# A change to a kernel

A Trainium2 kernel in raw Bass. Each change is traced through the code before it is run; then its result is given, and at the end why.

## The inputs

From the reference program:

~~~python
kernel_name = 'mk_seq_postln_d2_jaxref_r4_2c34e3'
~~~

The reference program's inputs, by name, type and shape:

~~~text
L0_attn_X: float32 [4, 1024, 256]
L0_attn_W_Q: float32 [8, 256, 32]
L0_attn_W_K: float32 [8, 256, 32]
L0_attn_W_V: float32 [8, 256, 32]
L0_attn_W_G: float32 [256, 256]
L0_attn_W_O: float32 [256, 256]
L0_attn_gn_weight: float32 [256]
L0_attn_gn_bias: float32 [256]
L0_ffn_w1_w: float32 [1024, 256]
L0_ffn_w1_s: float32 [1024]
L0_ffn_w2_w: float32 [1024, 256]
L0_ffn_w2_s: float32 [1024]
L0_ffn_h1_w: float32 [1024, 1024]
L0_ffn_h1_s: float32 [1024]
L0_ffn_h2_w: float32 [1024, 1024]
L0_ffn_h2_s: float32 [1024]
L0_ffn_w3_w: float32 [256, 1024]
L0_ffn_w3_s: float32 [256]
L1_attn_W_k: float32 [256, 256]
L1_attn_W_v: float32 [256, 256]
L1_attn_W_q: float32 [256, 256]
L1_ffn_W_r: float32 [256, 256]
L1_ffn_W_k: float32 [256, 256]
L1_ffn_W_v: float32 [256, 256]
L1_ffn_mu_r: float32 [256]
L1_ffn_mu_k: float32 [256]
~~~

## The kernel

This version passes the check below. Parts that the changes do not touch are left out, as marked.

~~~python
from contextlib import ExitStack
import concourse.bass as bass
from concourse import mybir
F32 = mybir.dt.float32
F32R = mybir.dt.float32r
I32 = mybir.dt.int32
ALU = mybir.AluOpType
ACT = mybir.ActivationFunctionType
AX_X = mybir.AxisListType.X
P = 128
BATCH, LENGTH, DIM = 4, 1024, 256
HEADS, HEAD = 8, 32
GROUPS, PER_GROUP = 2, 4
CHUNKS = LENGTH // P
KD = DIM // P
HID = 1024
KH = HID // P
NB, BS = 32, 8
HALF = NB // 2
TOK = BATCH * P
EPS = 1e-5
COL_W1, COL_W2 = 0, KD * HID
# ... lines 23 to 25 left out
FFN_COLS = COL_W3 + KH * DIM
RING = 4
LOOKS = 6
LOOK_STEP = 3752
LOOK_COLS = FFN_COLS - (LOOKS - 1) * LOOK_STEP
class Steps:
    def __init__(self, eng, sem, per_chunk):
        self.eng, self.sem, self.per_chunk = eng, sem, per_chunk
    def begin(self, c):
        self.c, self.k = c, 0
    def done(self, ins):
        ins.then_inc(self.sem, 1)
        self.k += 1
    def wait(self):
        self.eng.wait_ge(self.sem, self.c * self.per_chunk + self.k)
    def end(self):
        assert self.k == self.per_chunk, (self.k, self.per_chunk)
def build(nc, xT_d, x_d, rope_d, causal_d, ident_d, decay_d, wa_d, wo_d, gnw_d, gnb_d,
# ... lines 44 to 46 left out
    def sb(ctx, name, shape, dtype=F32):
        return ctx.enter_context(nc.sbuf_tensor(name, shape, dtype))
    def sem(ctx, name):
        return ctx.enter_context(nc.semaphore(name))
    with top:
        bank = [top.enter_context(nc.psum_tensor(f"bank{n}", [P, 512], F32)) for n in range(8)]
# ... lines 53 to 103 left out
        with ExitStack() as ctx:
# ... lines 105 to 169 left out
            N_GN = 7
            N_CONST = 7
# ... lines 172 to 185 left out
                def loads(c):
                    sp.wait_ge(proj_done, c * BATCH)
                    sp.dma_start(xT[:], xT_d[:, :, :, bass.ts(c, P)]).then_inc(xT_in, 16)
                    sp.wait_ge(rope_done, c * BATCH)
                    sp.dma_start(rope[:], rope_d[bass.ds(c, 1)].rearrange("o p a d -> (o p) a d")).then_inc(rope_in, 16)
                def loads_late(c):
                    sp.wait_ge(r1_done, c * 2)
                    sp.dma_start(xtok[:], x_rows(c)).then_inc(xtok_in, 16)
                    sp.wait_ge(ln1_done, c)
                    sp.dma_start(x1_rows(c - 1), r1[:]).then_inc(x1_out, 16)
                def x_rows(c):
                    return x_view[:, bass.ds(c, 1)].rearrange("p o b d -> p (o b) d")
                def x1_rows(c):
                    return x1_d[bass.ds(c, 1)].rearrange("o p b d -> (o p) b d")
# ... lines 200 to 205 left out
                def look_at(c):
                    if not isinstance(c, int):
                        sp.wait_ge(low_added, c - 1)
                    sp.dma_start(look[:], ffn_d[:, bass.ds((c - 1) * LOOK_STEP, LOOK_COLS)]).then_inc(look_in, 16)
# ... lines 210 to 226 left out
            def _(pe):
                pe.wait_ge(const_in, 16 * N_CONST)
                def project(c, b):
# ... lines 230 to 240 left out
                    ins.then_inc(proj_done, 1)
                def turn(c, b, first):
                    pe.wait_ge(rope_done, c * BATCH + b + 1)
                    if not first and b >= 2:
                        pe.wait_ge(r1_done, c * 2 + b - 3)
                    for t in range(4):
                        ins = nc.tensor.transpose(bank[4 + b][:, t * P:t * P + P],
                                                  qk[:, b, t * P:t * P + P], ident[:])
                    ins.then_inc(t_done, 1)
# ... lines 250 to 296 left out
                def body(c, last=False):
                    scores(c, 0)
                    if not last:
                        project(c + 1, 0)
                    outputs(c, 0)
                    outputs(c, 1)
                    scores(c, 1)
                    if not last:
                        project(c + 1, 1)
                    outputs(c, 2)
                    outputs(c, 3)
                    if not last:
                        project(c + 1, 2)
                        project(c + 1, 3)
                    out_product(c)
                    if not last:
                        for b in range(BATCH):
                            turn(c + 1, b, False)
# ... lines 315 to 324 left out
            def _(act):
                def value_gate(c, b, parity, first):
                    act.wait_ge(proj_done, c * BATCH + b + 1)
                    if not first:
                        act.wait_ge(y_done, (c - 1) * BATCH + b + 1)
                    nc.scalar.copy(v[:, b, :], bank[1][:, 0:DIM]).then_inc(v_done, 1)
                    nc.scalar.activation(gate[:, parity, b, :], bank[1][:, DIM:2 * DIM], ACT.Tanh,
                                         scale=0.5).then_inc(tanh_done, 1)
                def square(c, b):
                    act.wait_ge(centre_done, c * BATCH + b + 1)
                    nc.scalar.activation(ysq[:, b, :], y[:, b, :], ACT.Square).then_inc(ysq_done, 1)
                def z_transposed(c):
                    for k in range(KD):
                        act.wait_ge(zt_ps, c * 2 + k + 1)
                        nc.scalar.copy(zT[:, k, :], bank[4 + k][:]).then_inc(zT_done, 1)
                def turned_out(c):
                    for b in range(BATCH):
                        act.wait_ge(t_done, c * BATCH + b + 1)
                        nc.scalar.copy(qkT[:, b, :, :], bank[4 + b][:].rearrange("p (t n) -> p t n", t=4)
                                       ).then_inc(qkT_done, 1)
                def add_low_bits(c):
                    act.wait_ge(low_bits, c)
                    nc.scalar.activation(look[:], look[:].bitcast(I32), ACT.Copy,
                                         accum_out=low_sum[:, bass.ds(c, 1)]).then_inc(low_added, 1)
                def body(c, parity, last=False):
                    nxt = 1 - parity
                    if not last:
                        value_gate(c + 1, 0, nxt, False)
                    square(c, 0)
                    square(c, 1)
                    if not last:
                        value_gate(c + 1, 1, nxt, False)
                    square(c, 2)
                    square(c, 3)
                    if not last:
                        value_gate(c + 1, 2, nxt, False)
                        value_gate(c + 1, 3, nxt, False)
                    z_transposed(c)
                    if not last:
                        turned_out(c + 1)
                    if not (isinstance(c, int)):
                        add_low_bits(c)
# ... lines 367 to 378 left out
                def body(c):
                    pool.wait_ge(gn_ve, c + 1)
                    nc.gpsimd.tensor_tensor(rgn[:].rearrange("p b h -> p (b h)"), var[:].rearrange("p b h -> p (b h)"),
                                            inv_pow[:, 0:BATCH * HEADS], ALU.pow).then_inc(gn_rstd, 1)
                    pool.wait_ge(ve1, c + 1)
                    nc.gpsimd.tensor_tensor(rstd1[:], mv1[:, :, 1], inv_pow[:, 0:BATCH], ALU.pow).then_inc(rs1, 1)
# ... lines 385 to 390 left out
            def _(dve):
# ... lines 392 to 394 left out
                steps = Steps(dve, gn_steps, N_GN)
                def rotate(c, b, parity, first):
                    if b == 0:
                        dve.wait_ge(rope_in, (c + 1) * 16)
# ... lines 399 to 413 left out
                def masked(c, r):
                    dve.wait_ge(scores_done, c * 2 + r + 1)
                    for j in range(PER_GROUP):
                        nc.vector.tensor_tensor(
                            probs[:, j, :, :, :].rearrange("p b g n -> p (b g) n"),
                            bank[4 + j][:].rearrange("p (x n) -> p x n", n=P),
                            causal[:].unsqueeze(1).broadcast_to([P, 4, P]), ALU.mult).then_inc(probs_done, 1)
# ... lines 421 to 436 left out
                def variance(c):
                    dve.wait_ge(ysq_done, c * BATCH + BATCH)
                    vflat = var[:].rearrange("p b h -> p (b h)")
                    steps.done(nc.vector.tensor_reduce(vflat, ysq[:].rearrange("p b (h e) -> p (b h) e", e=HEAD),
                                                       AX_X, ALU.add))
                    steps.wait()
                    nc.vector.tensor_scalar(vflat, vflat, 1.0 / HEAD, EPS, ALU.mult, ALU.add).then_inc(gn_ve, 1)
                def gated(c, parity):
# ... lines 445 to 456 left out
                    nc.vector.scalar_tensor_tensor(out=y[:].rearrange("p b d -> p (b d)"),
                                                   in0=gate[:, parity, :, :].rearrange("p b d -> p (b d)"), scalar=0.5,
                                                   in1=y[:].rearrange("p b d -> p (b d)"), op0=ALU.mult,
                                                   op1=ALU.mult).then_inc(z_done, 1)
                def residual(c, first):
                    dve.wait_ge(xtok_in, (c + 1) * 16)
                    if not first:
# ... lines 464 to 471 left out
                    steps.end()
                def body(c, parity, first=False, last=False):
                    steps.begin(c)
                    masked(c, 0)
                    if not last:
                        rotate(c + 1, 0, 1 - parity, False)
                    collect(c, 0)
                    collect(c, 1)
                    masked(c, 1)
                    if not last:
                        rotate(c + 1, 1, 1 - parity, False)
                    collect(c, 2)
                    collect(c, 3)
                    variance(c)
                    if not last:
                        rotate(c + 1, 2, 1 - parity, False)
                    gated(c, parity)
                    if not last:
                        rotate(c + 1, 3, 1 - parity, False)
                    if not isinstance(c, int):
                        dve.wait_ge(look_in, c * 16)
                        w = look[:].bitcast(I32)
                        nc.vector.tensor_scalar(w, w, 0xFFF, None, ALU.bitwise_and).then_inc(low_bits, 1)
                    residual(c, first)
# ... lines 496 to 507 left out
        def shared(ctx):
            t = {}
            for name, shape in (
                    ("x1in", [P, BATCH, DIM]),
                    ("x1res", [P, BATCH, DIM]),
                    ("wide_a", [P, KD, TOK]),
                    ("wide_b", [P, KD, TOK]),
                    ("x2", [P, BATCH, DIM]),
                    ("x2res", [P, BATCH, DIM]),
                    ("kvq", [P, BATCH, 3 * DIM]),
                    ("S", [P, NB, BS, BS]),
                    ("tmp", [P, NB, BS, BS]),
                    ("norm", [P, BATCH, NB]),
                    ("root", [P, BATCH, NB]),
# ... lines 522 to 531 left out
            made.append(t)
            return t
        made = []
        with ExitStack() as ctx:
# ... lines 536 to 545 left out
        with ExitStack() as ctx:
            tw = shared(ctx)
            tw["a"] = sb(ctx, "hid_a", [P, KH, TOK])
            tw["b"] = sb(ctx, "hid_b", [P, KH, TOK])
            tw["ffn"] = sb(ctx, "ffn_w", [P, FFN_COLS])
        with ExitStack() as ctx:
            sem2 = lambda name: sem(ctx, name)
# ... lines 553 to 556 left out
            x1T_ps, x1T_done, x1lo_done = sem2("x1T_ps"), sem2("x1T_done"), sem2("x1lo_done")
            w12_ps, th_done, prod_mid, prod_done = sem2("w12_ps"), sem2("th_done"), sem2("prod_mid"), sem2("prod_done")
            hid_ps, act_done = sem2("hid_ps"), sem2("act_done")
            hi_done, lo_done = sem2("hi_done"), sem2("lo_done")
            w3_ps, scaled_done, r2_done = sem2("w3_ps"), sem2("scaled_done"), sem2("r2_done")
            ve2, rs2, ln2_steps, ln2_done = sem2("ve2"), sem2("rs2"), sem2("ln2_steps"), sem2("ln2_done")
            x2T_ps, x2T_done, kvq_ps, kvq_done = sem2("x2T_ps"), sem2("x2T_done"), sem2("kvq_ps"), sem2("kvq_done")
            ksq_done = sem2("ksq_done")
            scan_steps, tail_steps, x2_kept = sem2("scan_steps"), sem2("tail_steps"), sem2("x2_kept")
            pre_tanh, post_tanh = sem2("pre_tanh"), sem2("post_tanh")
            sq_done, sq_tanh = sem2("sq_done"), sem2("sq_tanh")
            ve3, rs3, ln3_steps, ln3_done = sem2("ve3"), sem2("rs3"), sem2("ln3_steps"), sem2("ln3_done")
            x3T_ps, x3T_col, x3T_done = sem2("x3T_ps"), sem2("x3T_col"), sem2("x3T_done")
            part_done, mixk_done, mixr_done = sem2("part_done"), sem2("mixk_done"), sem2("mixr_done")
            dk_ps, relu_done, kact_done = sem2("dk_ps"), sem2("relu_done"), sem2("kact_done")
            dr_ps, sig_done, dv_ps, gated4 = sem2("dr_ps"), sem2("sig_done"), sem2("dv_ps"), sem2("gated4")
            ve4, rs4, ln4_steps, ln4_done = sem2("ve4"), sem2("rs4"), sem2("ln4_steps"), sem2("ln4_done")
            N_FFN_IN = 11
            N_LN2, N_LN3, N_LN4 = 3, 6, 4
            N_NORM = 16
            N_SCAN = N_NORM + 2 * (BATCH - 1) + 2 * 4 * (BATCH - 1)
            N_TAIL = 2
            def pair(m):
                return (6, 4, 2, 0)[m % 4]
            SPLITS = 3 * KH
            def schedule(eng, body):
                for i in range(3):
                    body(i, True, i >= 1, i >= 2, i + 1 < CHUNKS)
                with eng.Fori(3, CHUNKS - 1) as i:
                    body(i, True, True, True, True)
                body(CHUNKS - 1, True, True, True, False)
                body(CHUNKS, False, True, True, False)
                body(CHUNKS + 1, False, False, True, False)
            def sync_program(sp, narrow_w):
                t = tn if narrow_w else tw
                def x1_rows(c):
                    return x1_d[bass.ds(c, 1)].rearrange("o p b d -> (o p) b d")
                def ring_load(c, n, free=None):
                    if free is not None:
                        sp.wait_ge(hid_ps, free)
                    sp.dma_start(t["ring"][:, n % RING].bitcast(F32).rearrange("p k n -> p (k n)"),
                                 ffn_s[:, COL_H1 + n * HID:COL_H1 + (n + 1) * HID]).then_inc(ring_in[n % RING], 16)
                out_view = out_d.rearrange("b (c p) d -> p c b d", p=P)
                sp.dma_start(t["x1in"][:], x1_rows(0)).then_inc(x1in_in, 16)
                sp.dma_start(t["x1res"][:], x1_rows(0)).then_inc(x1res_in, 16)
                if narrow_w:
                    for n in range(RING):
                        ring_load(0, n)
                else:
                    sp.dma_start(t["ffn"][:], ffn_d).then_inc(wide_in, 16)
                def body(i, ffn, scan, mix, more):
                    if more:
                        sp.wait_ge(x1T_ps, i * 2 + 2)
                        sp.dma_start(t["x1in"][:], x1_rows(i + 1)).then_inc(x1in_in, 16)
                    if scan and ffn:
                        sp.wait_ge(r2_done, i * 2)
                        sp.dma_start(t["x1res"][:], x1_rows(i)).then_inc(x1res_in, 16)
                    if ffn and narrow_w:
                        for n in range(RING, 2 * KH):
                            ring_load(i, n, i * 2 * KH + n - RING + 1)
                    if mix:
                        sp.wait_ge(ln4_done, i - 1)
                        sp.dma_start(out_view[:, bass.ds(i - 2, 1)].rearrange("p o b d -> p (o b) d"),
                                     t["y4"][:]).then_inc(out_done, 16)
                    if more and narrow_w:
                        for n in range(RING):
                            ring_load(i + 1, n, i * 2 * KH + 2 * KH - RING + n + 1)
                schedule(sp, body)
                sp.wait_ge(out_done, 16 * CHUNKS)
            def tensor_program(pe, narrow_w):
                t = tn if narrow_w else tw
                wide_a, wide_b, x2, x3 = t["wide_a"], t["wide_b"], t["x2"], t["x3"]
                pe.wait_ge(ffn_in, 16 * N_FFN_IN)
                if narrow_w:
                    pe.wait_ge(w123_in, 16 * 3)
                else:
                    pe.wait_ge(wide_in, 16)
                def weight(col, k, n, a, z):
                    return t["ffn"][:, col + k * n + a:col + k * n + z]
                def transposes(src, lo, ps):
                    for k in range(KD):
                        for b in range(BATCH):
                            ins = nc.tensor.transpose(bank[lo + k][:, b * P:b * P + P], src[:, b, k * P:k * P + P],
                                                      ident[:])
                        ins.then_inc(ps, 1)
                def x1_transposed(c):
                    pe.wait_ge(x1in_in, (c + 1) * 16)
                    transposes(t["x1in"], 6, x1T_ps)
                def product(out, pairs, first=True, last=True):
                    for n, (a, b) in enumerate(pairs):
                        ins = nc.tensor.matmul(out, a, b, start=(first and n == 0), stop=(last and n == len(pairs) - 1))
                    return ins
                def up(c, tiles, first=False):
                    if tiles[0] == 0:
                        pe.wait_ge(x1T_done, c * 2 + 2)
                        if narrow_w:
                            pe.wait_ge(x1lo_done, c * 2 + 2)
                    for m in tiles:
                        if m >= 4:
                            pe.wait_ge(prod_done, c * KH + m - 3)
                        elif m == 1 and not (isinstance(c, int) and c < 3):
                            pe.wait_ge(gated4, (c - 2) * 2)
                        elif m == 3 and not first:
                            pe.wait_ge(scaled_done, c * 2)
                        cols = slice(m * P, m * P + P)
                        for n in range(2):
                            if narrow_w:
                                w = (w1r, w2r)[n]
                                pairs = [(w[:, k, cols], x[:, k, :]) for k in range(KD) for x in (t["x1hi"], t["x1lo"])]
                            else:
                                pairs = [(weight((COL_W1, COL_W2)[n], k, HID, m * P, m * P + P), wide_a[:, k, :])
                                         for k in range(KD)]
                            ins = product(bank[pair(m) + n][:], pairs)
                        ins.then_inc(w12_ps, 1)
                def hidden(c, layer, m):
                    n = layer * KH + m
                    if not narrow_w:
                        if m == 0 and layer == 0:
                            pe.wait_ge(prod_done, c * KH + KH)
                        if m == 0 and layer == 1:
                            pe.wait_ge(act_done, c * 2 * KH + KH)
                        if n >= 4:
                            pe.wait_ge(act_done, c * 2 * KH + n - 3)
                        src = t["ab"[layer]]
                        ins = product(bank[m % 4][:],
                                      [(weight(COL_H1, n * KH + k, P, 0, P), src[:, k, :]) for k in range(KH)])
                        ins.then_inc(hid_ps, 1)
                        return
                    pe.wait_ge(ring_in[n % RING], c * (2 * KH // RING) * 16 + (n // RING + 1) * 16)
                    if n >= 4:
                        pe.wait_ge(hi_done, c * SPLITS + KH + n - 3)
                    else:
                        pe.wait_ge(prod_done, c * KH + KH)
                    hi, lo = (t["a_hi"], t["a_lo"]) if layer == 0 else (t["b_hi"], t["b_lo"])
                    w = t["ring"][:, n % RING]
                    if m == 0:
                        for k in range(KH):
                            pe.wait_ge(hi_done, c * SPLITS + layer * KH + k + 1)
                            product(bank[0][:], [(w[:, k, :], hi[:, k, :])], first=(k == 0), last=False)
                        pe.wait_ge(lo_done, c * SPLITS + layer * KH + KH)
                        ins = product(bank[0][:], [(w[:, k, :], lo[:, k, :]) for k in range(KH)], first=False)
                    else:
                        ins = product(bank[m % 4][:], [(w[:, k, :], x[:, k, :]) for k in range(KH) for x in (hi, lo)])
                    ins.then_inc(hid_ps, 1)
                def down(c):
                    if narrow_w:
                        pe.wait_ge(hi_done, c * SPLITS + 3 * KH)
                        pe.wait_ge(lo_done, c * SPLITS + 3 * KH)
                    else:
                        pe.wait_ge(act_done, c * 2 * KH + 2 * KH)
                    for b in range(BATCH):
                        rows = slice(b * P, b * P + P)
                        if narrow_w:
                            pairs = [(x[:, k, rows], w3r[:, k, :]) for k in range(KH) for x in (t["a_hi"], t["a_lo"])]
                        else:
                            pairs = [(t["a"][:, k, rows], weight(COL_W3, k, DIM, 0, DIM)) for k in range(KH)]
                        ins = product(bank[b // 2][:, (b % 2) * DIM:(b % 2) * DIM + DIM], pairs)
                        if b % 2:
                            ins.then_inc(w3_ps, 1)
                def scan_inputs(c):
                    pe.wait_ge(x2T_done, c * 2 + 2)
                    for b in range(BATCH):
                        lo = 4 if b % 2 == 0 else 6
                        if b >= 2:
                            pe.wait_ge(kvq_done, c * 2 * BATCH + 2 * (b - 1))
                        for n, (a, z) in enumerate(((0, 512), (512, 768))):
                            ins = product(bank[lo + n][:, 0:z - a],
                                          [(wide_b[:, k, b * P:b * P + P], wkvq[:, k, a:z]) for k in range(KD)])
                        ins.then_inc(kvq_ps, 1)
                def by_row(src, w, lo, ps):
                    for b in range(BATCH):
                        ins = product(bank[lo + b // 2][:, (b % 2) * DIM:(b % 2) * DIM + DIM],
                                      [(src[:, k, b * P:b * P + P], w[:, k, :]) for k in range(KD)])
                        if b % 2:
                            ins.then_inc(ps, 1)
                def mix_in(c):
                    pe.wait_ge(mixk_done, c * 2 + 2)
                    for m in range(KD):
                        product(bank[4 + m][:], [(wk[:, k, m * P:m * P + P], wide_a[:, k, :]) for k in range(KD)]
                                ).then_inc(dk_ps, 1)
                    pe.wait_ge(mixr_done, c * 2 + 2)
                    by_row(wide_b, wr, 6, dr_ps)
                def body(i, ffn, scan, mix, more):
                    c, d = i - 1, i - 2
                    if ffn:
                        up(i, range(2, KH), first=not scan)
                    if scan:
                        pe.wait_ge(ln2_done, c + 1)
                        if ffn:
                            pe.wait_ge(prod_done, i * KH + 6)
                        transposes(x2, 6, x2T_ps)
                        scan_inputs(c)
                    if mix:
                        pe.wait_ge(ln3_done, d + 1)
                        if scan:
                            pe.wait_ge(kvq_done, c * 2 * BATCH + 6)
                        transposes(x3, 4, x3T_ps)
                    if ffn:
                        for m in range(KH):
                            hidden(i, 0, m)
                    if mix:
                        mix_in(d)
                    if ffn:
                        hidden(i, 1, 0)
                    if mix:
                        pe.wait_ge(kact_done, d * 2 + 2)
                        by_row(wide_a, wv, 4, dv_ps)
                    if ffn:
                        hidden(i, 1, 1)
                        if more:
                            if mix:
                                pe.wait_ge(sig_done, d * 2 + 2)
                            elif scan:
                                pe.wait_ge(kvq_done, i * 2 * BATCH)
                            x1_transposed(i + 1)
                        for m in range(2, KH):
                            hidden(i, 1, m)
                        if more:
                            up(i + 1, range(2))
                        down(i)
                x1_transposed(0)
                up(0, range(2))
                schedule(pe, body)
            def scalar_program(act, narrow_w):
                t = tn if narrow_w else tw
                wide_a, wide_b, S, tmp, kvq, x2 = t["wide_a"], t["wide_b"], t["S"], t["tmp"], t["kvq"], t["x2"]
                x3T, y4 = t["x3T"], t["y4"]
                act.wait_ge(ffn_in, 16 * N_FFN_IN)
                act.wait_ge(prep, 9)
                def evacuate(dst, lo, c, ps, done):
                    for k in range(KD):
                        act.wait_ge(ps, c * 2 + k + 1)
                        nc.scalar.copy(dst[:, k, :], bank[lo + k][:]).then_inc(done, 1)
                def scan_tanh(c, n, hf):
                    act.wait_ge(pre_tanh, c * 8 + 2 * n + hf + 1)
                    half = S[:, hf * HALF:hf * HALF + HALF, :, :].rearrange("p n i j -> p (n i j)")
                    nc.scalar.activation(half, half, ACT.Tanh).then_inc(post_tanh, 1)
                def product_hi(c, m):
                    act.wait_ge(prod_done, c * KH + m + 1)
                    nc.scalar.copy(t["a_hi"][:, m, :], t["whole"][:, m % 4, :]).then_inc(hi_done, 1)
                def gelu(c, layer, m):
                    n = layer * KH + m
                    act.wait_ge(hid_ps, c * 2 * KH + n + 1)
                    scale = (hs1, hs2)[layer][:, m:m + 1]
                    if not narrow_w:
                        nc.scalar.activation(t["ba"[layer]][:, m, :], bank[m % 4][:], ACT.Gelu,
                                             scale=scale).then_inc(act_done, 1)
                        return
                    act.wait_ge(lo_done, c * SPLITS + KH + n - 3)
                    nc.scalar.activation(t["whole"][:, m % 4, :], bank[m % 4][:], ACT.Gelu, scale=scale).then_inc(act_done, 1)
                    nc.scalar.activation((t["b_hi"], t["a_hi"])[layer][:, m, :], bank[m % 4][:], ACT.Gelu,
                                         scale=scale).then_inc(hi_done, 1)
                def body(i, ffn, scan, mix, more):
                    c, d = i - 1, i - 2
                    started = isinstance(i, int) and i == 0
                    if ffn:
                        for m in range(KH):
                            if not narrow_w:
                                if m == 0 and not started:
                                    act.wait_ge(w3_ps, i * 2)
                                dst = t["a"][:, m, :]
                            else:
                                if m >= 4 or not started:
                                    act.wait_ge(lo_done, i * SPLITS + m - 3)
                                dst = t["whole"][:, m % 4, :]
                            act.wait_ge(w12_ps, i * KH + m + 1)
                            nc.scalar.activation(dst, bank[pair(m)][:], ACT.Tanh, scale=s1half[:, m:m + 1]
                                                 ).then_inc(th_done, 1)
                            if narrow_w and m >= 1:
                                product_hi(i, m - 1)
                        if narrow_w:
                            product_hi(i, KH - 1)
                    if scan:
                        evacuate(wide_b, 6, c, x2T_ps, x2T_done)
                    def silu_tanh():
                        act.wait_ge(sq_done, (d + 1) * 2 * BATCH)
                        nc.scalar.activation(tmp[:, 0:HALF, :, :].rearrange("p n i j -> p (n i j)"),
                                             t["Sq"][:].rearrange("p b d -> p (b d)"), ACT.Tanh,
                                             scale=0.5).then_inc(sq_tanh, 1)
                    def kvq_out(b):
                        lo = 4 if b % 2 == 0 else 6
                        act.wait_ge(kvq_ps, c * BATCH + b + 1)
                        if mix:
                            act.wait_ge(sq_done, (c - 1) * 2 * BATCH + 2 * b + 2)
                        nc.scalar.copy(kvq[:, b, 0:512], bank[lo][:]).then_inc(kvq_done, 1)
                        nc.scalar.copy(kvq[:, b, 512:768], bank[lo + 1][:, 0:DIM]).then_inc(kvq_done, 1)
                    def part(dst, nu):
                        for k in range(KD):
                            nc.scalar.activation(dst[:, k, :].rearrange("p (b n) -> p b n", b=BATCH),
                                                 x3T[:, k, :, 0:P], ACT.Copy, scale=nu[:, k:k + 1]).then_inc(part_done, 1)
                    if scan:
                        kvq_out(0)
                    if mix:
                        silu_tanh()
                    if scan:
                        for b in range(1, BATCH):
                            kvq_out(b)
                        act.wait_ge(kvq_done, (c + 1) * 2 * BATCH)
                        if mix:
                            act.wait_ge(ln3_steps, (c - 1) * N_LN3 + 3)
                        nc.scalar.activation(tmp[:, 0:HALF, :, :].rearrange("p n i j -> p (n i j)").rearrange(
                            "p (b d) -> p b d", b=BATCH), kvq[:, :, 0:DIM], ACT.Square).then_inc(ksq_done, 1)
                    if mix:
                        nc.scalar.copy(x3T[:, :, :, 0], x3T[:, :, :, P]).then_inc(x3T_col, 1)
                        act.wait_ge(x3T_col, d + 1)
                        for k in range(KD):
                            act.wait_ge(x3T_ps, d * 2 + k + 1)
                            nc.scalar.copy(x3T[:, k, :, 1:P + 1], bank[4 + k][:].rearrange("p (b n) -> p b n", b=BATCH)
                                           ).then_inc(x3T_done, 1)
                        act.wait_ge(x3T_done, d * 2 + 2)
                        if not (isinstance(i, int) and i == 2):
                            act.wait_ge(dv_ps, d * 2)
                        part(wide_a, nu_k)
                        part(wide_b, nu_r)
                    if scan:
                        nc.scalar.copy(t["x2res"][:], x2[:]).then_inc(x2_kept, 1)
                    for n in range(2 * KH):
                        if ffn:
                            gelu(i, n // KH, n % KH)
                        if scan:
                            if n == 2:
                                scan_tanh(c, 0, 0)
                                scan_tanh(c, 0, 1)
                            if n in (5, 7, 9, 12, 14):
                                half = (5, 7, 0, 9, 12, 14).index(n)
                                scan_tanh(c, 1 + half // 2, half % 2)
                        if n == KH - 1:
                            if mix:
                                act.wait_ge(dk_ps, d * 2 + 2)
                                for k in range(KD):
                                    nc.scalar.activation(wide_a[:, k, :], bank[4 + k][:], ACT.Relu).then_inc(relu_done, 1)
                                act.wait_ge(relu_done, d * 2 + 2)
                                for k in range(KD):
                                    nc.scalar.activation(wide_a[:, k, :], wide_a[:, k, :], ACT.Square).then_inc(kact_done, 1)
                                if not (isinstance(i, int) and i == 2):
                                    act.wait_ge(out_done, (i - 2) * 16)
                                for r in range(2):
                                    act.wait_ge(dr_ps, d * 2 + r + 1)
# ... lines 895 to 897 left out
                            if scan:
                                scan_tanh(c, 2, 0)
                        if more and n == KH + 1:
                            evacuate(t["x1hi"] if narrow_w else wide_a, 6, i + 1, x1T_ps, x1T_done)
                evacuate(t["x1hi"] if narrow_w else wide_a, 6, 0, x1T_ps, x1T_done)
                schedule(act, body)
            def gpsimd_program(pool, narrow_w):
                t = tn if narrow_w else tw
                def root(dst, src, n, expo, ready, done, c):
                    pool.wait_ge(ready, c + 1)
                    nc.gpsimd.tensor_tensor(dst, src, expo[:, 0:n], ALU.pow).then_inc(done, 1)
                def low_part(layer, m, c):
                    hi, lo = (t["b_hi"], t["b_lo"]) if layer == 1 else (t["a_hi"], t["a_lo"])
                    pool.wait_ge(hi_done, c * SPLITS + layer * KH + m + 1)
                    nc.gpsimd.tensor_tensor(lo[:, m, :], t["whole"][:, m % 4, :], hi[:, m, :].bitcast(F32),
                                            ALU.subtract).then_inc(lo_done, 1)
                def body(i, ffn, scan, mix, more):
                    if scan:
                        root(t["rstd2"][:], t["mv2"][:, :, 1], BATCH, inv_pow, ve2, rs2, i - 1)
                    if ffn and narrow_w:
                        for m in range(KH):
                            low_part(0, m, i)
                    if mix:
                        root(t["rstd3"][:], t["mv3"][:, :, 1], BATCH, inv_pow, ve3, rs3, i - 2)
                    for n in range(2 * KH):
                        if ffn and narrow_w:
                            low_part(1 + n // KH, n % KH, i)
                        if mix and n == KH + 1:
                            root(t["rstd4"][:], t["mv4"][:, :, 1], BATCH, inv_pow, ve4, rs4, i - 2)
                schedule(pool, body)
            def vector_program(dve, narrow_w):
                t = tn if narrow_w else tw
                wide_a, wide_b, S, tmp, kvq = t["wide_a"], t["wide_b"], t["S"], t["tmp"], t["kvq"]
                x3T, y4, x2, x3, Sq, delta = t["x3T"], t["y4"], t["x2"], t["x3"], t["Sq"], t["delta"]
                dve.wait_ge(ffn_in, 16 * N_FFN_IN)
                nc.vector.tensor_scalar(s1half[:], s1[:], 0.5, None, ALU.mult).then_inc(prep, 1)
# ... lines 934 to 941 left out
                dve.wait_ge(prep, 9)
                ln2, ln3, ln4 = (Steps(dve, ln2_steps, N_LN2), Steps(dve, ln3_steps, N_LN3),
                                 Steps(dve, ln4_steps, N_LN4))
                scan, tail = Steps(dve, scan_steps, N_SCAN), Steps(dve, tail_steps, N_TAIL)
                kb4 = kvq[:, :, 0:DIM].rearrange("p b (n j) -> p b n j", j=BS)
                def x1_low(c):
                    for k in range(KD):
                        dve.wait_ge(x1T_done, c * 2 + k + 1)
                        nc.vector.tensor_tensor(t["x1lo"][:, k, :], bank[6 + k][:], t["x1hi"][:, k, :].bitcast(F32),
                                                ALU.subtract).then_inc(x1lo_done, 1)
                def product(c, m):
                    w = t["whole"][:, m % 4, :] if narrow_w else t["a"][:, m, :]
                    dve.wait_ge(th_done, c * KH + m + 1)
                    nc.vector.scalar_tensor_tensor(out=w, in0=w, scalar=1.0, in1=bank[pair(m)][:], op0=ALU.add,
                                                   op1=ALU.mult).then_inc(prod_mid, 1)
                    dve.wait_ge(prod_mid, c * KH + m + 1)
                    nc.vector.scalar_tensor_tensor(out=w, in0=bank[pair(m) + 1][:],
                                                   scalar=s12half[:, m:m + 1], in1=w,
                                                   op0=ALU.mult, op1=ALU.mult).then_inc(prod_done, 1)
                def key_norms(c):
                    scan.begin(c)
                    x, y, z = (t[n][:].rearrange("p b n -> p (b n)") for n in ("norm", "root", "newton"))
                    dve.wait_ge(ksq_done, c + 1)
                    scan.done(nc.vector.tensor_reduce(x, tmp[:, 0:HALF, :, :].rearrange("p n i j -> p (n i) j"),
                                                      AX_X, ALU.add))
# ... lines 967 to 994 left out
                def parts(s, hf):
                    n0 = hf * HALF
                    k, v, q = (kvq[:, s, a * DIM + n0 * BS:a * DIM + (n0 + HALF) * BS].rearrange(
                        "p (n j) -> p n j", j=BS) for a in range(3))
                    return k, v, q, S[:, n0:n0 + HALF], tmp[:, n0:n0 + HALF]
                def along_j(x):
                    return x.unsqueeze(2).broadcast_to([P, HALF, BS, BS])
                def along_i(x):
                    return x.unsqueeze(3).broadcast_to([P, HALF, BS, BS])
                def first_update(c):
                    for hf in range(2):
                        k, v, q, s, _ = parts(0, hf)
                        nc.vector.tensor_tensor(s, along_i(v), along_j(k), ALU.mult).then_inc(pre_tanh, 1)
                def read_out(c, s, hf, steps):
                    k, v, q, st, w = parts(s, hf)
                    dve.wait_ge(post_tanh, c * 8 + 2 * s + hf + 1)
                    steps.done(nc.vector.tensor_tensor(w, st, along_j(q), ALU.mult))
                    steps.wait()
                    nc.vector.tensor_reduce(Sq[:, s, hf * HALF * BS:(hf + 1) * HALF * BS].rearrange(
                        "p (n i) -> p n i", i=BS), w, AX_X, ALU.add).then_inc(sq_done, 1)
# ... lines 1015 to 1027 left out
                def scan_step(c, s):
                    for hf in range(2):
                        read_out(c, s, hf, scan)
                        update(c, s + 1, hf)
                def scan_out(c):
                    tail.begin(c)
                    for hf in range(2):
                        read_out(c, BATCH - 1, hf, tail)
                    tail.end()
                    ln3.begin(c)
                    dve.wait_ge(sq_tanh, c + 1)
                    dve.wait_ge(x2_kept, c + 1)
                    sqf = Sq[:].rearrange("p b d -> p (b d)")
                    thf = tmp[:, 0:HALF, :, :].rearrange("p n i j -> p (n i j)")
                    x3f = x3[:].rearrange("p b d -> p (b d)")
                    ln3.done(nc.vector.scalar_tensor_tensor(out=x3f, in0=thf, scalar=1.0, in1=sqf,
                                                            op0=ALU.add, op1=ALU.mult))
                    ln3.wait()
                    ln3.done(nc.vector.scalar_tensor_tensor(out=x3f, in0=x3f, scalar=0.5, in1=sqf,
                                                            op0=ALU.mult, op1=ALU.mult))
                    ln3.wait()
                    ln3.done(nc.vector.tensor_tensor(x3[:], x3[:], t["x2res"][:], ALU.add))
                    layernorm(dve, ln3, x3, t["mv3"], t["rstd3"], ve3, rs3, c, ln3_done)
                    ln3.end()
                def mix_inputs(d, n, dst, mu, done):
                    for k in range(KD):
                        dve.wait_ge(part_done, d * 4 + 2 * n + k + 1)
                        w = dst[:, k, :].rearrange("p (b n) -> p b n", b=BATCH)
                        nc.vector.scalar_tensor_tensor(out=w, in0=x3T[:, k, :, 1:P + 1], scalar=mu[:, k:k + 1],
                                                       in1=w, op0=ALU.mult, op1=ALU.add).then_inc(done, 1)
# ... lines 1058 to 1072 left out
                def ffn_out(c):
                    ln2.begin(c)
                    dve.wait_ge(x1res_in, (c + 1) * 16)
                    for n in range(2):
                        dve.wait_ge(w3_ps, c * 2 + n + 1)
                        nc.vector.tensor_tensor(x2[:, 2 * n:2 * n + 2, :],
                                                bank[n][:].rearrange("p (b d) -> p b d", b=2),
                                                s3[:].unsqueeze(1).broadcast_to([P, 2, DIM]),
                                                ALU.mult).then_inc(scaled_done, 1)
                    for n in range(2):
                        dve.wait_ge(scaled_done, c * 2 + n + 1)
                        w = x2[:, 2 * n:2 * n + 2, :]
                        nc.vector.tensor_tensor(w, w, t["x1res"][:, 2 * n:2 * n + 2, :], ALU.add).then_inc(r2_done, 1)
                    dve.wait_ge(r2_done, c * 2 + 2)
                    layernorm(dve, ln2, x2, t["mv2"], t["rstd2"], ve2, rs2, c, ln2_done)
                    ln2.end()
                def body(i, ffn, has_scan, mix, more):
                    c, d = i - 1, i - 2
                    if has_scan:
                        ffn_out(c)
                    if ffn:
                        for m in range(KH):
                            product(i, m)
                    if mix:
                        scan_out(d)
                    if has_scan:
                        key_norms(c)
                        first_update(c)
                    if mix:
                        mix_inputs(d, 0, wide_a, mu_k, mixk_done)
                        mix_inputs(d, 1, wide_b, mu_r, mixr_done)
                    if has_scan:
                        scan_step(c, 0)
                        scan_step(c, 1)
                    if mix:
                        mix_result(d)
                    if more and narrow_w:
                        x1_low(i + 1)
                    if has_scan:
                        scan_step(c, 2)
                        scan.end()
                if narrow_w:
                    x1_low(0)
                schedule(dve, body)
            block = ctx.enter_context(nc.Block())
            @block.sync
            def _(sp):
                flag = sp.value_load(wide_flag[0:1, 0:1], min_val=0, max_val=1)
                with sp.If(flag > 0):
                    sync_program(sp, False)
                with sp.Else():
                    sync_program(sp, True)
            @block.tensor
            def _(pe):
                flag = pe.value_load(wide_flag[0:1, 0:1], min_val=0, max_val=1)
                with pe.If(flag > 0):
                    tensor_program(pe, False)
                with pe.Else():
                    tensor_program(pe, True)
            @block.scalar
            def _(act):
                flag = act.value_load(wide_flag[0:1, 0:1], min_val=0, max_val=1)
                with act.If(flag > 0):
                    scalar_program(act, False)
                with act.Else():
                    scalar_program(act, True)
            @block.gpsimd
            def _(pool):
                flag = pool.value_load(wide_flag[0:1, 0:1], min_val=0, max_val=1)
                with pool.If(flag > 0):
                    gpsimd_program(pool, False)
                with pool.Else():
                    gpsimd_program(pool, True)
            @block.vector
            def _(dve):
                flag = dve.value_load(wide_flag[0:1, 0:1], min_val=0, max_val=1)
                with dve.If(flag > 0):
                    vector_program(dve, False)
                with dve.Else():
                    vector_program(dve, True)
def tables():
# ... lines 1154 to 1160 left out
    sign = np.tile([-1.0, 1.0], half)
# ... lines 1162 to 1164 left out
    for n, (s, power) in enumerate(((scale, local), (1.0 / scale, -local))):
        decay = gammas[None, :] ** power[:, None]
        for m, trig in enumerate((np.cos(angle), np.sin(angle))):
            row = np.repeat(trig * s, 2, axis=1) * (sign if m else 1.0)
            rope[:, m, n] = decay[:, :, None] * row[:, None, :]
    rope = rope.reshape(CHUNKS, P, 2, 2 * DIM)
    causal = np.triu(np.ones((P, P)))
    across = np.zeros((P, GROUPS, P))
    for g in range(GROUPS):
        for j in range(PER_GROUP):
            r = slice(j * HEAD, (j + 1) * HEAD)
            across[r, g, r] = gammas[g * PER_GROUP + j] ** P
    return {n: np.ascontiguousarray(a, dtype=np.float32) for n, a in
            dict(rope=rope, causal=causal, ident=np.eye(P), decay=across).items()}
def kernel(**inputs):
# ... lines 1180 to 1183 left out
    def tiles(w):
        return w.reshape(-1, P, w.shape[1]).transpose(1, 0, 2)
    def columns(w):
        return w.reshape(-1, P).T
    def by_output_tile(w):
        return w.reshape(KH, P, KH, P).transpose(1, 2, 0, 3).reshape(P, -1)
    X = a["L0_attn_X"]
# ... lines 1191 to 1198 left out
        ffn=np.concatenate([
            tiles(a["L0_ffn_w1_w"].T).reshape(P, -1), tiles(a["L0_ffn_w2_w"].T).reshape(P, -1),
            by_output_tile(a["L0_ffn_h1_w"].T), by_output_tile(a["L0_ffn_h2_w"].T),
            tiles(a["L0_ffn_w3_w"].T).reshape(P, -1)], axis=1),
# ... lines 1203 to 1210 left out
    t = {n: nc.dram_tensor(f"{n}_dram", x.shape, mybir.dt.from_np(x.dtype), kind="ExternalInput").ap()
         for n, x in arrays.items()}
    t_out = nc.dram_tensor("out_dram", (BATCH, LENGTH, DIM), F32, kind="ExternalOutput").ap()
    t_x1 = nc.dram_tensor("x1_dram", (CHUNKS, P, BATCH, DIM), F32, kind="Internal").ap()
    t_ffn = nc.dram_tensor("ffn_copy_dram", (P, FFN_COLS), F32, kind="Internal").ap()
# ... lines 1216 to 1222 left out
~~~

## The check

Each version is built for the chip and then run in the instruction-level simulator with its race detector on. The run must end, and the outputs must be finite and agree with the reference within bounds. A version can fail by a data race, a semaphore race, a deadlock, NaN or inf, wrong values, a read of memory that it has not written, or a refusal by the build. The simulator fills memory that was never written with NaN and refuses most reads of bytes that still belong to an earlier tile. The race detector takes semaphore waits and drains, with what follows from them, as order. Queue order serves between TensorE's matmuls and transposes, except in the row-tile case below; on another engine it does not order a compute instruction's write after an earlier compute instruction's read, whatever the distance. It also counts as data races, when nothing orders them, two engines on one PSUM bank and 32-partition quadrant, reads included; two matmuls from different row tiles of one tiling mode into one bank and quadrant; and two Pool instructions in which different Q7 cores both read or both write the same 16 partitions, the cores being counted from each operand's start partition. A wait on an engine's compute instruction covers its earlier compute instructions. Most reads of SBUF or PSUM bytes last written under another tensor's name are refused, padding included.

## Change 1, to the kernel above

~~~diff
--- before.py
+++ after.py
@@ -577,7 +577,7 @@
             N_SCAN = N_NORM + 2 * (BATCH - 1) + 2 * 4 * (BATCH - 1)
             N_TAIL = 2
             def pair(m):
-                return (6, 4, 2, 0)[m % 4]
+                return (6, 4, 2, 6, 4, 0, 2, 0)[m]
             SPLITS = 3 * KH
             def schedule(eng, body):
                 for i in range(3):
@@ -652,12 +652,18 @@
                         if narrow_w:
                             pe.wait_ge(x1lo_done, c * 2 + 2)
                     for m in tiles:
-                        if m >= 4:
-                            pe.wait_ge(prod_done, c * KH + m - 3)
+                        before = {3: 0, 4: 1, 6: 2, 7: 5}
+                        if m in before:
+                            pe.wait_ge(prod_done, c * KH + before[m] + 1)
                         elif m == 1 and not (isinstance(c, int) and c < 3):
                             pe.wait_ge(gated4, (c - 2) * 2)
-                        elif m == 3 and not first:
+                        elif m == 5 and not first:
                             pe.wait_ge(scaled_done, c * 2)
+                        elif m == 2 and not (isinstance(c, int) and c == 0):
+                            if narrow_w:
+                                pe.wait_ge(hi_done, c * SPLITS)
+                            else:
+                                pe.wait_ge(act_done, c * 2 * KH)
                         cols = slice(m * P, m * P + P)
                         for n in range(2):
                             if narrow_w:
@@ -739,20 +745,27 @@
                 def body(i, ffn, scan, mix, more):
                     c, d = i - 1, i - 2
                     if ffn:
-                        up(i, range(2, KH), first=not scan)
+                        up(i, range(3, KH - 1), first=not scan)
                     if scan:
                         pe.wait_ge(ln2_done, c + 1)
                         if ffn:
-                            pe.wait_ge(prod_done, i * KH + 6)
+                            pe.wait_ge(prod_done, i * KH + 4)
                         transposes(x2, 6, x2T_ps)
+                    if ffn:
+                        up(i, [KH - 1])
+                    if scan:
+                        if ffn:
+                            pe.wait_ge(prod_done, i * KH + 5)
                         scan_inputs(c)
+                    if ffn:
+                        hidden(i, 0, 0)
                     if mix:
                         pe.wait_ge(ln3_done, d + 1)
                         if scan:
                             pe.wait_ge(kvq_done, c * 2 * BATCH + 6)
                         transposes(x3, 4, x3T_ps)
                     if ffn:
-                        for m in range(KH):
+                        for m in range(1, KH):
                             hidden(i, 0, m)
                     if mix:
                         mix_in(d)
@@ -772,10 +785,10 @@
                         for m in range(2, KH):
                             hidden(i, 1, m)
                         if more:
-                            up(i + 1, range(2))
+                            up(i + 1, range(3))
                         down(i)
                 x1_transposed(0)
-                up(0, range(2))
+                up(0, range(3))
                 schedule(pe, body)
             def scalar_program(act, narrow_w):
                 t = tn if narrow_w else tw
@@ -822,11 +835,18 @@
                             act.wait_ge(w12_ps, i * KH + m + 1)
                             nc.scalar.activation(dst, bank[pair(m)][:], ACT.Tanh, scale=s1half[:, m:m + 1]
                                                  ).then_inc(th_done, 1)
-                            if narrow_w and m >= 1:
+                            if narrow_w and m == 2:
+                                if not started:
+                                    act.wait_ge(w3_ps, i * 2)
+                                product_hi(i, 0)
+                                product_hi(i, 1)
+                            if narrow_w and m >= 3:
                                 product_hi(i, m - 1)
+                            if scan and m == KH - 2:
+                                evacuate(wide_b, 6, c, x2T_ps, x2T_done)
                         if narrow_w:
                             product_hi(i, KH - 1)
-                    if scan:
+                    elif scan:
                         evacuate(wide_b, 6, c, x2T_ps, x2T_done)
                     def silu_tanh():
                         act.wait_ge(sq_done, (d + 1) * 2 * BATCH)
@@ -844,19 +864,7 @@
                         for k in range(KD):
                             nc.scalar.activation(dst[:, k, :].rearrange("p (b n) -> p b n", b=BATCH),
                                                  x3T[:, k, :, 0:P], ACT.Copy, scale=nu[:, k:k + 1]).then_inc(part_done, 1)
-                    if scan:
-                        kvq_out(0)
-                    if mix:
-                        silu_tanh()
-                    if scan:
-                        for b in range(1, BATCH):
-                            kvq_out(b)
-                        act.wait_ge(kvq_done, (c + 1) * 2 * BATCH)
-                        if mix:
-                            act.wait_ge(ln3_steps, (c - 1) * N_LN3 + 3)
-                        nc.scalar.activation(tmp[:, 0:HALF, :, :].rearrange("p n i j -> p (n i j)").rearrange(
-                            "p (b d) -> p b d", b=BATCH), kvq[:, :, 0:DIM], ACT.Square).then_inc(ksq_done, 1)
-                    if mix:
+                    def mix_parts():
                         nc.scalar.copy(x3T[:, :, :, 0], x3T[:, :, :, P]).then_inc(x3T_col, 1)
                         act.wait_ge(x3T_col, d + 1)
                         for k in range(KD):
@@ -869,10 +877,26 @@
                         part(wide_a, nu_k)
                         part(wide_b, nu_r)
                     if scan:
-                        nc.scalar.copy(t["x2res"][:], x2[:]).then_inc(x2_kept, 1)
+                        kvq_out(0)
+                        kvq_out(1)
+                    if mix:
+                        silu_tanh()
+                    if scan:
+                        kvq_out(2)
+                        kvq_out(3)
+                        act.wait_ge(kvq_done, (c + 1) * 2 * BATCH)
+                        if mix:
+                            act.wait_ge(ln3_steps, (c - 1) * N_LN3 + 3)
+                        nc.scalar.activation(tmp[:, 0:HALF, :, :].rearrange("p n i j -> p (n i j)").rearrange(
+                            "p (b d) -> p b d", b=BATCH), kvq[:, :, 0:DIM], ACT.Square).then_inc(ksq_done, 1)
                     for n in range(2 * KH):
                         if ffn:
                             gelu(i, n // KH, n % KH)
+                        if n == 0:
+                            if mix:
+                                mix_parts()
+                            if scan:
+                                nc.scalar.copy(t["x2res"][:], x2[:]).then_inc(x2_kept, 1)
                         if scan:
                             if n == 2:
                                 scan_tanh(c, 0, 0)
@@ -1091,7 +1115,7 @@
                     if has_scan:
                         ffn_out(c)
                     if ffn:
-                        for m in range(KH):
+                        for m in range(3, KH):
                             product(i, m)
                     if mix:
                         scan_out(d)
@@ -1111,8 +1135,13 @@
                     if has_scan:
                         scan_step(c, 2)
                         scan.end()
+                    if more:
+                        for m in range(3):
+                            product(i + 1, m)
                 if narrow_w:
                     x1_low(0)
+                for m in range(3):
+                    product(0, m)
                 schedule(dve, body)
             block = ctx.enter_context(nc.Block())
             @block.sync
~~~

### Trace

1. Hunks in order.
- `pair(m)`: tiles 0..7 now use bank pairs 6,4,2,6,4,0,2,0.
- `up`: new waits on `prod_done`, `scaled_done` (m=5), `hi_done`/`act_done` (m=2).
- PE `body`: tiles 3..6 first, tile 7 after the x2 transposes, `hidden(i,0,0)` before the x3 transposes, tiles 0..2 of i+1 before `down(i)`.
- ACT tanh loop: `product_hi` 0 and 1 at m=2 behind `w3_ps`; `evacuate(wide_b...)` after m=6.
- ACT: the mix block becomes `mix_parts`, run after `gelu(i,0,0)` with the `x2res` copy; `silu_tanh` follows `kvq_out(1)`.
- DVE: `product(i+1,0..2)` ends body i; a prologue runs `product(0,0..2)`.

2. Does the end of DVE body i wait on something it blocks? `product(i+1,m)` waits `th_done >= (i+1)*8+m+1`, raised at the top of ACT body i+1. ACT body i ends with gelu n=15 and scan_tanh at n=14. The tanh waits `w12_ps` from `up(i+1, range(3))`, issued before `down(i)`. Narrow: `act.wait_ge(lo_done, i * SPLITS + m - 3)` for i+1, m=0..2 is 24i+21..23, from Pool body i. Wide: m=0 waits `w3_ps >= (i+1)*2`, from `down(i)`, which needs only `act_done`. PE tile 1 waits `gated4 >= (c-2)*2`, from `mix_result(i-2)`, earlier in DVE body i. No cycle here.

3. Top of body i. PE tile 3 waits `prod_done >= 8i+1`, tile 4 8i+2, both from DVE body i-1. Tile 5 waits `scaled_done >= 2i` from `ffn_out(i-1)`, first in DVE body i. Tile 6 waits 8i+3. Then `ln2_done >= i`, `prod_done >= 8i+4` (product 3), transposes into 6,7. Tile 7 waits 8i+6 (product 5). ACT runs tanh 3..6, with `product_hi(m-1)` waiting products up to 5, then evacuates on `x2T_ps`, then tanh 7. Products 3..6 need tanh 3..6 only. Evacuate needs `ln2_done` and product 3. Tile 7 needs product 5. The chain resolves. For i=0, `first=True`, tile 5 is the first use of banks 0,1.

4. Banks, reuse by reuse.
- 6,7: tile 0 waits `x1T_done` (and `x1lo_done`); tile 3 after product 0; x2 transposes after product 3; `scan_inputs` waits `x2T_done >= c*2+2`.
- 4,5: tile 1 after `gated4`; at c=2 no wait, but the last reader is `kvq_out(2)` of ACT body 1, and PE passed `x1T_done`, later on ACT. Tile 4 after product 1; `scan_inputs` after 8i+5 (product 4).
- 2,3: tile 2 of c waits `hi_done >= 24c`, the last gelu of body c-1 (8 product_hi + 16 gelu per chunk), which covers every gelu read. Wide: `act_done >= 16c`. Tile 6 after product 2. `hidden` m=2,3 follow 8i+8.
- 0,1: `down(i-1)` follows hidden(1,7); it waits `hi_done >= 24i`. Tile 5 after `ffn_out` reads; tile 7 after product 5; `hidden(i,0,0)` waits 8i+8.
- ACT against DVE on one bank: product m waits tanh m. Each next tanh on that bank follows a matmul that followed the product. `ffn_out` reads 0,1 while tanh reads 6, 4, 2. No shared bank.

5. `whole` and `a_hi` (narrow). Tanh(i+1,m), m=0..2, overwrites slot m, last read by Pool `low_part(2, m+4, i)`, count 24i+16+m+5 = 24(i+1)+m-3: matched. `product_hi(i,0)` writes `a_hi[:,0]`, read by `down(i-1)`; the new `act.wait_ge(w3_ps, i * 2)` covers it. Pool's `a_lo` write follows `hi_done`. `hi_done` order is still 0..7.

6. Wide `a`: tanh m=0 waits `w3_ps`, and DVE writes follow `th_done`. Closed by the kept line.

7. `wide_b`. The evacuation writes it earlier, after m=6. Its last reader is `by_row(wide_b, wr...)` in PE body i-1; the wait on `x2T_ps` covers earlier PE instructions. Last writers: `mix_inputs` on DVE before that matmul. `part(wide_b)` follows the `x3T_ps` wait, which PE raises after `scan_inputs`. Ordered.

8. `wide_a` (wide branch). Tile 7 reads it before the x3 transposes; `part(wide_a)` follows `x3T_ps`. `up(i+1,0..2)` reads after `x1T_done`. Fine on both.

9. `mix_parts` after `gelu(i,0,0)`. Gelu 0 needs `hidden(i,0,0)`: `prod_done >= 8i+8`, `hi_done` 1..8, `lo_done >= 24i+8`. Pool body: root rstd2, eight `low_part(0,m)`, then rstd3. All reachable. Gelu's `lo_done >= 24i+5` too. PE then waits `ln3_done >= d+1` and `kvq_done >= 8c+6`. `scan_out(d)` needs `sq_tanh`, issued before gelu 0, and `x2_kept >= d+1` = i-1, from ACT body i-1 (bodies 1..i-1 give i-1). Pool rstd3 follows `low_part(0,7)`, which needs `product_hi(7)`, before kvq. No cycle. `hidden(i,0,1)` follows the x3 transposes, gelu 1 follows `mix_parts`: consistent. At i=8,9 `ffn` is false and n==0 still runs `mix_parts` once; `elif scan` evacuates at i=8.

10. `x2res` copy. It overwrites bytes read by `scan_out(d)`. With mix, `mix_parts` waits `x3T_ps`, behind `ln3_done`: ordered. At i=1 there is no earlier reader. It reads `x2`, written by ln2; ACT passed `x2T_ps`, behind `ln2_done`. `x2` is next written by `ffn_out(i)` after `w3_ps`, behind the last gelu on ACT, later than the copy; a wait covers earlier ones. At i=8 no further `ffn_out` exists.

11. `silu_tanh` after `kvq_out(1)`. `kvq_out(b)` waits `sq_done >= (c-1)*8+2b+2`; b=1 gives 8d+4, from `scan_step` of the previous DVE body. `silu_tanh` waits 8d+8, from the tail of `scan_out(d)`, which follows product 7. Product 7 needs tanh 7, earlier on ACT. `kvq_out(1)` needs PE b=1 only. `kvq_out(3)` waits 8d+8 as well. `tmp` write follows the last `read_out`; the Square waits `ln3_steps`. Tail reads need `post_tanh` from ACT body i-1. Closed.

12. Do new products at the end of DVE body i meet ACT on a bank or `whole`? Products 0..2 touch 6,7,4,5,2,3, after their tanh. Next, tanh 3 writes slot 3 after `lo_done >= 24(i+1)`; tanh 4 writes slot 0 after 24(i+1)+1, behind product_hi 0 behind product 0. `x1_low(i+1)` reads 6,7 before tile 0 is written. Counts: `prod_mid`, `prod_done` stay 8 per chunk in order; i=7 has `more` false, so no product for chunk 8.

13. Wait legality: `before[m]` uses Python m. In `Fori(3,7)` c=i+1 is symbolic; `hi_done >= c*24` is positive. `hi_done` has one incrementing engine. `x3T` column copy: `x3T[...,0]` write and the `1:P+1` writes against DVE `mix_inputs(d-1)` reads. ACT passed `dk_ps`/`dr_ps` in body i-1, behind `mixk_done`/`mixr_done`. The column-0 write follows `part` reads of body i-1 on the same engine, ordered through `part_done`, DVE, PE and `dr_ps`. `mix_result`, `layernorm`, `update` and lines 895 to 897 are left out.

14. Weighing. No cycle and no unordered pair follows from the printed lines. The riskiest new accesses are tile 2 into banks 2,3 before `down`, closed by `pe.wait_ge(hi_done, c * SPLITS)`, and `product_hi(i,0)` over `a_hi`, closed by `act.wait_ge(w3_ps, i * 2)`. The version should pass.

Verdict before the run: it passes the check (chance of passing: 80 in 100).

### Result

The version passed the check.

## Why change 1 passed

A near version failed with a data race:

~~~text
PsumBankConflict: PSUM bank conflict (core 0): PE WRITE(bank2) and the earlier Activation READ(bank2) both use PSUM bank 2, partitions 0-31, and nothing orders them: the earlier instruction is Activation instruction #200 and engine PE is only synchronized with Activation instructions through #194.
Prior Instruction I-7106 : ACT Activation out=[dt.float32r@a_hi_set+3072:[[4096, 128], [1, 512]]] in=[dt.float32@bank2_set:[[512, 128], [1, 512]], 0, dt.float32@hs2_set+6:[[8, 128], [1, 1]], 0] func=ActivationFunctionType.Gelu  update:S[hi_done]++1
[cut]
~~~

From that version to this one:

~~~diff
--- before.py
+++ after.py
@@ -660,4 +660,9 @@
                         elif m == 5 and not first:
                             pe.wait_ge(scaled_done, c * 2)
+                        elif m == 2 and not (isinstance(c, int) and c == 0):
+                            if narrow_w:
+                                pe.wait_ge(hi_done, c * SPLITS)
+                            else:
+                                pe.wait_ge(act_done, c * 2 * KH)
                         cols = slice(m * P, m * P + P)
                         for n in range(2):
~~~

The change gives tile 2 of `up` a new place: `up(i + 1, range(3))` now issues it at the end of PE body i, before `down(i)`, and `pair(2)` is 2, so it writes banks 2 and 3. The last readers of those banks are the gelu activations of `hidden(i, 1, 6)` and `hidden(i, 1, 7)` on ACT. In the old kernel tile 2 ran at the top of the next body, after `down` had waited `hi_done >= c * SPLITS + 3 * KH`, and that wait protected it.

The added branch restores the order. For tile 2 of chunk c, `pe.wait_ge(hi_done, c * SPLITS)` waits for 24c: 8 `product_hi` and 16 gelu increments per chunk, so the last gelu of chunk c-1. The wide branch waits `act_done >= c * 2 * KH`, 16c.

The near version lacks this branch. Its message names a PE write to bank2 against a Gelu that reads bank2, writes `a_hi` at +3072 (6 × 512) and scales by `hs2` +6: the second activation of `gelu(c, 1, 6)`. The PE write is tile 2's first matmul: it is the next PE write to bank 2 after `hidden(c, 1, 6)`, and the later writes to that bank follow waits on `prod_done` that lie behind later ACT instructions. The rule, from the check and the Trainium skill, PSUM — Partial Sum Buffer: two engines on one bank and quadrant need a semaphore between them, and the chip raises a collision error when their accesses overlap in time.

The trace in hindsight. Step 4 decided it: it counted `hi_done >= 24c` as the last gelu of the previous chunk and named it as the guard for banks 2 and 3; step 14 ranked that access first, which the near version confirms. The `gated4` order for banks 4 and 5 (steps 2 and 4) rested on the left-out `mix_result`, and steps 10 and 11 partly on `layernorm` and `update`. The pass settles these for the branch that ran; the near message shows the narrow branch (`a_hi`, `hi_done`). The wide branch checks of steps 6 and 8 and the `act_done` wait are likely not run.

To carry over. When a matmul is moved ahead of a wait on its own queue, find the last reader on another engine of the PSUM banks it writes, and check that a wait before the new position reaches that reader's count.
